# A change to a kernel

A Trainium2 kernel in raw Bass. Each change is traced through the code before it is run; then its result is given, and at the end why.

## The inputs

From the reference program:

~~~python
kernel_name = 'mk_rec_standalone_d1_rec_6c5955'
_drawn_inputs = setup_inputs
def setup_inputs(seed: int = 0):
    np.random.seed(seed)
    _w = jnp.asarray
    def _rec_inputs():
        import jax
        import jax.numpy as jnp
        _rk = jax.random.key(seed)
        r_x = -0.000611745 + 1.00059 * jax.random.normal(jax.random.fold_in(_rk, 1), (1024, 39, 16), jnp.float32)
        return r_x
    r_x = _rec_inputs()
    def _L0_rec_setup():
        import jax, jax.numpy as jnp
        import numpy as np
        F0 = 39
        CIN_SIZES = [128, 128, 128]
        B, D = (4096, 16)
        def _cin_forward(x, weights, biases):
            x0 = x
            xk = x
            fields = [F0] + CIN_SIZES
            outs = []
            for idx, s in enumerate(CIN_SIZES):
                fk = fields[idx]
                w = weights[idx].reshape(F0, fk, s)
                out = jnp.einsum('bid,bjd,ijs->bsd', x0, xk, w) + biases[idx][None, :, None]
                outs.append(out)
                xk = out
            res = jnp.concatenate(outs[1:], axis=1)
            return jnp.sum(res, axis=-1)
        key = jax.random.key(seed)
        ks = jax.random.split(key, 7)
        fields = [F0] + CIN_SIZES
        inp = {'x': jax.random.normal(ks[0], (B, F0, D), dtype=jnp.float32)}
        for i, s in enumerate(CIN_SIZES):
            m = fields[i] * F0
            inp[f'w{i}'] = jax.random.normal(ks[1 + 2 * i], (m, s), dtype=jnp.float32) * (2.0 / (m + s)) ** 0.5
            inp[f'b{i}'] = jax.random.normal(ks[2 + 2 * i], (s,), dtype=jnp.float32) * 0.02
        return inp
    _L0_rec_all = _L0_rec_setup()
    _L0_rec_in = {k: v for k, v in _L0_rec_all.items() if k in ('w0', 'b0', 'w1', 'b1', 'w2', 'b2', )}
    del _L0_rec_all
    return {
        "r_x": r_x,
        "L0_rec_w0": _L0_rec_in["w0"],
        "L0_rec_b0": _L0_rec_in["b0"],
        "L0_rec_w1": _L0_rec_in["w1"],
        "L0_rec_b1": _L0_rec_in["b1"],
        "L0_rec_w2": _L0_rec_in["w2"],
        "L0_rec_b2": _L0_rec_in["b2"],
    }
def setup_inputs(seed=0):
    import zlib
    import numpy as np
    out = dict(_drawn_inputs(seed))
    spreads = {}
    factors = {'L0_rec_b0': 3.951}
    for name, (base, spread) in spreads.items():
        noise = np.random.default_rng([zlib.crc32(name.encode()), seed]).standard_normal(out[name].shape)
        drawn = base * np.exp(spread * noise) if base else spread * noise
        out[name] = jnp.asarray(drawn.astype(out[name].dtype))
    for name, factor in factors.items():
        out[name] = (out[name] * factor).astype(out[name].dtype)
    return out
~~~

## The kernel

This version passes the check below.

~~~python
import concourse.bass as bass
from concourse import mybir
from contextlib import ExitStack
B, F, D, S = 1024, 39, 16, 128
N = B * D
CH = 1024
NCH = N // CH
HB = 512
CB = CH // D
REP = 128 // F
R3 = REP * F
SHIFTS = (F + 1) // 2
NT = -(-SHIFTS // REP)
NG = CH // 128
GB = 128 // D
FX = F + 1
PB = 2 * CB
PAIRS = NCH // 2
LOW_LAG = 2
LEAD = 4
ZR, ZHR, ZLR, XR = 5, 6, 5, 2
def rows_of(t):
    return min(REP, SHIFTS - REP * t) * F
AFTER = dict(zip((20, 22, 24, 26, 28, 30, 32), range(NT)))
SEQ = [u for i in range(F) for u in [("o1", i)] + ([("o0", AFTER[i])] if i in AFTER else [])]
U = len(SEQ)
FIELD = [SEQ.index(("o1", i)) for i in range(F)]
TILE = [SEQ.index(("o0", t)) for t in range(NT)]
ALL = range(U)
DVE_LOW = [k for k in ALL if k % 5 in (0, 2)]
POOL_LOW = [k for k in ALL if k not in DVE_LOW]
def ring(size):
    short = next(k for k in range(U) if (U - k * (size - 1)) % size == 0)
    long = (U - short * (size - 1)) // size
    return [s for run in [size] * long + [size - 1] * short for s in range(run)]
ZS, ZHS, ZLS = ring(ZR), ring(ZHR), ring(ZLR)
def present(c):
    return TILE if isinstance(c, int) and c < 0 else FIELD if isinstance(c, int) and c == NCH - 1 else list(ALL)
def count(c, k, among=ALL):
    before_first = len([u for u in TILE if u in among])
    rank = len([u for u in present(c) if u in among and u <= k])
    return rank if isinstance(c, int) and c < 0 else before_first + c * len(among) + rank
def holder(slots, c, k):
    held = [u for u in present(c) if u < k and slots[u] == slots[k]]
    if held:
        return c, held[-1]
    if isinstance(c, int) and c < 0:
        return None
    held = [u for u in present(c - 1) if slots[u] == slots[k]]
    return (c - 1, held[-1]) if held else None
PE_TURN = {1: 0, 2: 1}
PE_G = {4 + g: g for g in range(NG)}
PE_LAYER2 = {12 + n: range(6 * n, min(6 * n + 6, F)) for n in range(7)}
ACT_O1 = 2
ACT_TURN = {5: 0, 6: 1}
ACT_G = {8 + g: g for g in range(NG)}
ACT_Y2 = 22
ACT_X3 = {17: 0, 21: 1}
ACT_O0 = 36
DVE_X3 = {19: 0, 23: 1}
def cin_kernel(nc: bass.Bass, xr, xt, w0, b0, w1, b1, w2, b2, out):
    f32, f32r, bf16 = mybir.dt.float32, mybir.dt.float32r, mybir.dt.bfloat16
    ALU, ACT = mybir.AluOpType, mybir.ActivationFunctionType
    ctx = ExitStack()
    with ctx:
        def sb(name, shape, dt=f32):
            return ctx.enter_context(nc.sbuf_tensor(name, shape, dt))
        def sem(name):
            return ctx.enter_context(nc.semaphore(name))
        w1h = sb("w1h", [128, F, S], f32r)
        w1l = sb("w1l", [128, F, S], f32r)
        w2s = sb("w2s", [128, F, S])
        w0h = sb("w0h", [R3, NT, S], f32r)
        w0l = sb("w0l", [R3, NT, S], f32r)
        bias = sb("bias", [128, 3])
        b2x = sb("b2x", [128, 1])
        pick = sb("pick", [R3, F, S], bf16)
        one_hot = sb("one_hot", [R3, F])
        minus = sb("minus", [R3, 2])
        ident = sb("ident", [128, 128])
        ones = sb("ones", [128, NG])
        xa = sb("xa", [R3, CH])
        xs = sb("xs", [R3, XR, CH])
        x3 = sb("x3", [R3, 2, CH], bf16)
        o0 = sb("o0", [128, 2, CH])
        z = sb("z", [128, ZR, CH])
        zh = sb("zh", [128, ZHR, CH], f32r)
        zl = sb("zl", [128, ZLR, CH], f32r)
        o1 = sb("o1", [128, CH])
        o1t = sb("o1t", [128, NG, 128])
        rest = o1[0:R3, :]
        part = o1t[0:R3, 0:NG // 2, :].rearrange("p g j -> p (g j)").bitcast(bf16)
        xd = sb("xd", [128, NG, GB, FX])
        gs = sb("gs", [128, FX, PB])
        y2 = sb("y2", [128, PB])
        w1raw = gs[:, 0:F, 0:S]
        w0a = o0[0:R3, 1, 0:NT * S].rearrange("p (t s) -> p t s", t=NT)
        w0b = z[0:R3, ZR - 1, 0:NT * S].rearrange("p (t s) -> p t s", t=NT)
        xb_p = [ctx.enter_context(nc.psum_tensor(f"xb{i}", [128, CH], f32)) for i in range(2)]
        o1_p = ctx.enter_context(nc.psum_tensor("o1_p", [128, CH], f32))
        misc = ctx.enter_context(nc.psum_tensor("misc", [128, 2, HB], f32))
        w1_in = [sem(f"w1_in{q}") for q in range(3)]
        w2_in, w0_in, bias_in = sem("w2_in"), sem("w0_in"), sem("bias_in")
        ones_in, xa_in, xd_in = sem("ones_in"), sem("xa_in"), sem("xd_in")
        xs_in = [sem(f"xs_in{k}") for k in range(XR)]
        zeroed, consts, picks, ones_set = sem("zeroed"), sem("consts"), sem("picks"), sem("ones_set")
        w0_folded = sem("w0_folded")
        w0_ready, w1h_ready, w1l_ready, b2_ready = sem("w0_ready"), sem("w1h_ready"), sem("w1l_ready"), sem("b2_ready")
        part_ready, rest_ready, x3_ready = sem("part_ready"), sem("rest_ready"), sem("x3_ready")
        o0_ready = sem("o0_ready")
        xb_ready, z_ready, zh_ready = sem("xb_ready"), sem("z_ready"), sem("zh_ready")
        low_dve, low_pool, unit_used = sem("low_dve"), sem("low_pool"), sem("unit_used")
        half_summed, o1_ready, turned, o1t_ready = sem("half_summed"), sem("o1_ready"), sem("turned"), sem("o1t_ready")
        gs_free = sem("gs_free")
        g_summed, g_ready, y2_summed, y2_ready = sem("g_summed"), sem("g_ready"), sem("y2_summed"), sem("y2_ready")
        stored = sem("stored")
        def chunks(eng, chunk):
            chunk(0, 0, None)
            with eng.Fori(0, PAIRS - 1) as p:
                chunk(2 * p + 1, 1, p)
                chunk(2 * p + 2, 0, p)
            chunk(NCH - 1, 1, PAIRS - 1)
        def await_unit(eng, sem_, unit, among=ALL):
            if unit is not None:
                eng.wait_ge(sem_, count(*unit, among))
        def await_low(eng, unit):
            if unit is not None:
                on_dve = unit[1] in DVE_LOW
                await_unit(eng, low_dve if on_dve else low_pool, unit, DVE_LOW if on_dve else POOL_LOW)
        def first(c):
            return isinstance(c, int) and c == 0
        def last(c):
            return isinstance(c, int) and c == NCH - 1
        def make_low(eng, c, k, done):
            p = rows(k)
            await_unit(eng, zh_ready, (c, k))
            await_unit(eng, unit_used, holder(ZLS, c, k))
            eng.tensor_tensor(zl[0:p, ZLS[k], :], z[0:p, ZS[k], :], zh[0:p, ZHS[k], :].bitcast(f32),
                              ALU.subtract).then_inc(done, 1)
        def rows(k):
            return 128 if SEQ[k][0] == "o1" else rows_of(SEQ[k][1])
        block = ctx.enter_context(nc.Block())
        @block.sync
        def _(sp):
            def load_xa(c):
                if not first(c):
                    await_unit(sp, z_ready, (c - 2, TILE[-1]))
                for r in range(REP):
                    sp.dma_start(xa[F * r:F * r + F, :], xr[0:F, bass.ds(c * CH, CH)]).then_inc(xa_in, 16)
            def load_shifts(c, tiles):
                for t in tiles:
                    user = (c - 1, TILE[t - XR]) if t >= XR else \
                        None if first(c) else (c - 2, TILE[max(u for u in range(NT) if u % XR == t)])
                    await_unit(sp, z_ready, user)
                    for r in range(rows_of(t) // F):
                        k = REP * t + r
                        sp.dma_start(xs[F * r:F * r + F, t % XR, :], xr[k:k + F, bass.ds(c * CH, CH)])\
                          .then_inc(xs_in[t % XR], 16)
            def load_diagonal(c):
                if not first(c):
                    sp.wait_ge(g_summed, c * NG)
                src = xt[bass.ds(c * CH, CH), :].rearrange("(g b d) f -> b d g f", g=NG, b=GB)
                for b in range(GB):
                    sp.dma_start(xd[D * b:D * b + D, :, b, 0:F], src[b]).then_inc(xd_in, 16)
            def store(pair):
                sp.wait_ge(g_ready, (pair + 1) * 2 * NG)
                sp.dma_start(out[0:S, bass.ds(pair * PB, PB)], gs[:, F, :]).then_inc(stored, 16)
                sp.wait_ge(y2_ready, pair + 1)
                sp.dma_start(out[S:2 * S, bass.ds(pair * PB, PB)], y2[:, :]).then_inc(stored, 16)
                sp.wait_ge(stored, (pair + 1) * 32)
                sp.sem_inc(gs_free, 1)
            def step(c):
                if not last(c):
                    load_xa(c + 1)
                    load_shifts(c + 1, range(XR))
                load_diagonal(c)
                if not last(c):
                    load_shifts(c + 1, range(XR, NT))
            load_xa(0)
            load_shifts(0, range(XR))
            for q in range(3):
                sp.dma_start(w1raw[:, 13 * q:13 * q + 13, :],
                             w1[13 * 128 * q:13 * 128 * (q + 1), :].rearrange("(i j) s -> j i s", j=128))\
                  .then_inc(w1_in[q], 16)
            load_shifts(0, range(XR, NT))
            sp.wait_ge(ones_set, 2)
            with nc.allow_non_contiguous_dma(reason="single ones, once"):
                for b in range(GB):
                    sp.dma_start(xd[D * b:D * b + D, :, b, F:FX], ones[0:D, :]).then_inc(ones_in, 16)
            step(0)
            with sp.Fori(0, PAIRS - 1) as p:
                step(2 * p + 1)
                step(2 * p + 2)
                store(p)
            step(NCH - 1)
            store(PAIRS - 1)
            sp.wait_ge(stored, NCH * 16)
        @block.gpsimd
        def _(pool):
            pool.memset(w0b, 0.0).then_inc(zeroed, 1)
            pool.memset(ones[:, :], 1.0).then_inc(ones_set, 1)
            pool.memset(xd[:, :, :, :], 0.0).then_inc(ones_set, 1)
            pool.memset(ident[:, :], 0.0).then_inc(consts, 1)
            pool.memset(one_hot[:, :], 0.0).then_inc(consts, 1)
            pool.memset(minus[:, :], -1.0).then_inc(consts, 1)
            pool.wait_ge(consts, 3)
            for r in range(REP):
                pool.affine_select(out=one_hot[:, :], in_=one_hot[:, :], compare_op=ALU.not_equal, fill=1.0,
                                   base=-F * r, pattern=[[-1, F]], channel_multiplier=1).then_inc(consts, 1)
                pool.wait_ge(consts, 4 + r)
            for r in range(2):
                pool.affine_select(out=minus[:, r:r + 1], in_=minus[:, r:r + 1], compare_op=ALU.is_ge, fill=0.0,
                                   base=-F * (r + 1), pattern=[[0, 1]], channel_multiplier=1).then_inc(consts, 1)
            pool.affine_select(out=ident[:, :], in_=ident[:, :], compare_op=ALU.not_equal, fill=1.0,
                               base=0, pattern=[[-1, 128]], channel_multiplier=1).then_inc(consts, 1)
            def chunk(c, par, pair):
                for k in present(c):
                    if k in POOL_LOW:
                        make_low(pool, c, k, low_pool)
            chunk(-1, 1, None)
            chunks(pool, chunk)
        @block.scalar
        def _(act):
            act.wait_ge(zeroed, 1)
            for w, dst in ((w0[0], w0a), (w0[1], w0b)):
                for r in range(REP):
                    k = r if r or dst is w0a else REP
                    act.dma_start(dst[F * r:F * r + F, k // REP:k // REP + len(range(k, SHIFTS, REP)), :],
                                  w[:, k:SHIFTS:REP, :]).then_inc(w0_in, 16)
            with nc.allow_non_contiguous_dma(reason="short bias columns"):
                for k, b in enumerate((b0, b1, b2)):
                    act.dma_start(bias[:, k:k + 1], b.rearrange("(s a) -> s a", a=1)).then_inc(bias_in, 16)
            act.dma_start(w2s[:, :, :], w2.rearrange("(i j) s -> j i s", j=128)).then_inc(w2_in, 16)
            def take_part(c, k):
                if k == 0:
                    act.wait_ge(xa_in, (c + 1) * 16 * REP)
                    act.activation(part, xa[:, :], ACT.Copy).then_inc(part_ready, 1)
                else:
                    act.wait_ge(rest_ready, c + 1)
                    act.activation(part, rest, ACT.Copy).then_inc(part_ready, 1)
            def finish_o0(c, par):
                await_unit(act, unit_used, (c - 1, TILE[-1]))
                for h in range(2):
                    act.activation(o0[:, par, h * HB:(h + 1) * HB], misc[:, h, :], ACT.Identity,
                                   bias=bias[:, 0:1]).then_inc(o0_ready, 1)
            def finish_o1(c):
                for h in range(2):
                    if h == 0:
                        act.wait_ge(half_summed, c + 1)
                    else:
                        await_unit(act, unit_used, (c, FIELD[-1]))
                    act.activation(o1[:, h * HB:(h + 1) * HB], o1_p[:, h * HB:(h + 1) * HB], ACT.Identity,
                                   bias=bias[:, 1:2]).then_inc(o1_ready, 1)
            def copy_turned(c, h):
                act.wait_ge(turned, 2 * c + h + 1)
                act.activation(o1t[:, 4 * h:4 * h + 4, :].rearrange("p g j -> p (g j)"), misc[:, h, :],
                               ACT.Copy).then_inc(o1t_ready, 1)
            def copy_g(c, par, pair, g):
                if g == 0 and par == 0:
                    act.wait_ge(gs_free, pair + 1)
                act.wait_ge(g_summed, c * NG + g + 1)
                at = par * CB + g * GB
                act.activation(gs[:, :, at:at + GB], misc[:, g % 2, 0:GB * FX].rearrange("p (b f) -> p f b", b=GB),
                               ACT.Copy).then_inc(g_ready, 1)
            def finish_y2(pair):
                act.wait_ge(y2_summed, pair + 1)
                act.activation(y2[:, :], misc[:, 0, 0:PB], ACT.Identity, bias=b2x[:, 0:1]).then_inc(y2_ready, 1)
            def chunk(c, par, pair):
                for k in present(c):
                    p = rows(k)
                    await_unit(act, z_ready, (c, k))
                    await_unit(act, unit_used, holder(ZHS, c, k))
                    act.activation(zh[0:p, ZHS[k], :], z[0:p, ZS[k], :], ACT.Copy).then_inc(zh_ready, 1)
                    what, i = SEQ[k]
                    if what == "o0":
                        continue
                    if not first(c):
                        if i == ACT_O1:
                            finish_o1(c - 1)
                        if i in ACT_TURN:
                            copy_turned(c - 1, ACT_TURN[i])
                        if i in ACT_G:
                            copy_g(c - 1, 1 - par, pair, ACT_G[i])
                        if i == ACT_Y2 and par == 0:
                            finish_y2(pair)
                    if not last(c):
                        if i in ACT_X3:
                            take_part(c + 1, ACT_X3[i])
                        if i == ACT_O0:
                            finish_o0(c + 1, 1 - par)
            take_part(0, 0)
            take_part(0, 1)
            chunk(-1, 1, None)
            for q in range(3):
                act.wait_ge(w1_in[q], 16)
                act.activation(w1h[:, 13 * q:13 * q + 13, :], w1raw[:, 13 * q:13 * q + 13, :], ACT.Copy)\
                   .then_inc(w1h_ready, 1)
                if q == 0:
                    act.wait_ge(bias_in, 48)
                    finish_o0(0, 0)
            chunks(act, chunk)
            finish_o1(NCH - 1)
            for h in range(2):
                copy_turned(NCH - 1, h)
            for g in range(NG):
                copy_g(NCH - 1, 1, PAIRS - 1, g)
            finish_y2(PAIRS - 1)
        @block.vector
        def _(dve):
            def make_rest(c):
                if first(c):
                    dve.wait_ge(consts, 4 + REP + 1)
                dve.wait_ge(part_ready, 2 * c + 1)
                dve.scalar_tensor_tensor(out=rest, in0=part, scalar=minus[:, 0:1], in1=xa[:, :],
                                         op0=ALU.mult, op1=ALU.add).then_inc(rest_ready, 1)
            def make_x3(c, par):
                dve.wait_ge(part_ready, 2 * c + 2)
                dve.scalar_tensor_tensor(out=x3[:, par, :], in0=part, scalar=minus[:, 1:2], in1=rest,
                                         op0=ALU.mult, op1=ALU.add).then_inc(x3_ready, 1)
            def make_pairs(c, k):
                t = SEQ[k][1]
                p = rows_of(t)
                held = [u for u in range(NT) if u % XR == t % XR]
                loads = [16 * (rows_of(u) // F) for u in held]
                dve.wait_ge(xs_in[t % XR], (c + 1) * sum(loads) + sum(loads[:held.index(t) + 1]))
                if t == 0:
                    dve.wait_ge(xa_in, (c + 2) * 16 * REP)
                dve.tensor_tensor(z[0:p, ZS[k], :], xs[0:p, t % XR, :], xa[0:p, :], ALU.mult).then_inc(z_ready, 1)
            def make_product(c, par, k):
                i = SEQ[k][1]
                dve.wait_ge(xb_ready, c * F + i + 1)
                if i == 0:
                    dve.wait_ge(o0_ready, 2 * c + 2)
                dve.tensor_tensor(z[:, ZS[k], :], xb_p[(i + par) % 2][:, :], o0[:, par, :], ALU.mult)\
                   .then_inc(z_ready, 1)
            def chunk(c, par, pair):
                now = present(c)
                for n, k in enumerate(now + [None] * LOW_LAG):
                    if k is not None:
                        user = holder(ZS, c, k)
                        await_unit(dve, zh_ready, user)
                        await_low(dve, user)
                        make_product(c, par, k) if SEQ[k][0] == "o1" else make_pairs(c, k)
                    if n >= LOW_LAG and now[n - LOW_LAG] in DVE_LOW:
                        make_low(dve, c, now[n - LOW_LAG], low_dve)
                    if k is not None and SEQ[k][0] == "o1" and SEQ[k][1] in DVE_X3 and not last(c):
                        if DVE_X3[SEQ[k][1]] == 0:
                            make_rest(c + 1)
                        else:
                            make_x3(c + 1, 1 - par)
            make_rest(0)
            make_x3(0, 0)
            dve.wait_ge(w0_in, 16 * 2 * REP)
            ends = [(0, NT - 1, R3), (NT - 1, NT, rows_of(NT - 1))]
            for n, (a, b, p) in enumerate(ends):
                dve.tensor_tensor(w0a[0:p, a:b, :], w0a[0:p, a:b, :], w0b[0:p, a:b, :], ALU.add).then_inc(w0_folded, 1)
            for n, (a, b, p) in enumerate(ends):
                dve.wait_ge(w0_folded, n + 1)
                dve.tensor_copy(w0h[0:p, a:b, :], w0a[0:p, a:b, :]).then_inc(w0_ready, 1)
            for n, (a, b, p) in enumerate(ends):
                dve.wait_ge(w0_ready, n + 1)
                dve.tensor_tensor(w0l[0:p, a:b, :], w0a[0:p, a:b, :], w0h[0:p, a:b, :].bitcast(f32),
                                  ALU.subtract).then_inc(w0_ready, 1)
            chunk(-1, 1, None)
            dve.wait_ge(consts, 4 + REP)
            dve.tensor_copy(pick[:, :, :], one_hot[:, :].unsqueeze(2).broadcast_to([R3, F, S])).then_inc(picks, 1)
            dve.wait_ge(bias_in, 48)
            dve.tensor_scalar(b2x[:, :], bias[:, 2:3], float(D), None, ALU.mult).then_inc(b2_ready, 1)
            for q in range(3):
                dve.wait_ge(w1h_ready, q + 1)
                dve.tensor_tensor(w1l[:, 13 * q:13 * q + 13, :], w1raw[:, 13 * q:13 * q + 13, :],
                                  w1h[:, 13 * q:13 * q + 13, :].bitcast(f32), ALU.subtract).then_inc(w1l_ready, 1)
            dve.wait_ge(w1l_ready, 3)
            dve.sem_inc(gs_free, 1)
            chunks(dve, chunk)
        @block.tensor
        def _(pe):
            def spread(c, par, i):
                if i == 0:
                    pe.wait_ge(x3_ready, c + 1)
                user = (c, FIELD[i - 2]) if i >= 2 else None if first(c) else (c - 1, FIELD[i - 2])
                await_unit(pe, z_ready, user)
                for h in range(2):
                    mm = pe.matmul(xb_p[(i + par) % 2][:, h * HB:(h + 1) * HB], pick[:, i, :],
                                   x3[:, par, h * HB:(h + 1) * HB], start=True, stop=True)
                mm.then_inc(xb_ready, 1)
            def products(c, k, acc, wh, wl, start, stop, halves_apart=False):
                p = rows(k)
                at = [slice(h * HB, (h + 1) * HB) for h in range(2)]
                await_unit(pe, zh_ready, (c, k))
                def high(h):
                    if k == 0 and not first(c):
                        pe.wait_ge(o1_ready, 2 * c - 1 + h)
                    pe.matmul(acc[h], wh, zh[0:p, ZHS[k], at[h]], start=start, stop=False)
                    pe.matmul(acc[h], wl, zh[0:p, ZHS[k], at[h]], start=False, stop=False)
                def low(h):
                    return pe.matmul(acc[h], wh, zl[0:p, ZLS[k], at[h]], start=False, stop=stop)
                high(0)
                if halves_apart:
                    await_low(pe, (c, k))
                    low(0).then_inc(half_summed, 1)
                    high(1)
                else:
                    high(1)
                    await_low(pe, (c, k))
                    low(0)
                low(1).then_inc(unit_used, 1)
            def layer1(c, i):
                if first(c) and i % 13 == 0:
                    pe.wait_ge(w1l_ready, i // 13 + 1)
                products(c, FIELD[i], [o1_p[:, 0:HB], o1_p[:, HB:CH]], w1h[:, i, :], w1l[:, i, :],
                         i == 0, i == F - 1, halves_apart=(i == F - 1))
            def layer0(c, par, pair, t):
                p = rows_of(t)
                if t == 0 and pair is not None:
                    if par == 0:
                        pe.wait_ge(y2_ready, pair + 1)
                    pe.wait_ge(g_ready, c * NG)
                products(c, TILE[t], [misc[:, 0, :], misc[:, 1, :]], w0h[0:p, t, :], w0l[0:p, t, :],
                         t == 0, t == NT - 1)
            def turn(c, h):
                pe.wait_ge(o1_ready, 2 * c + h + 1)
                if h == 0 and not last(c):
                    pe.wait_ge(o0_ready, 2 * c + 4)
                for g in range(4):
                    k = (4 * h + g) * 128
                    mm = pe.transpose(misc[:, h, g * 128:(g + 1) * 128], o1[:, k:k + 128], ident[:, :])
                mm.then_inc(turned, 1)
            def g_sum(c, g):
                if g == 0:
                    pe.wait_ge(o1t_ready, 2 * c + 2)
                    pe.wait_ge(xd_in, (c + 1) * 16 * GB)
                if g >= 2:
                    pe.wait_ge(g_ready, c * NG + g - 1)
                pe.matmul(misc[:, g % 2, 0:GB * FX], o1t[:, g, :], xd[:, g, :, :].rearrange("p b f -> p (b f)"),
                          start=True, stop=True).then_inc(g_summed, 1)
            def layer2(c, fields):
                if fields[0] == 0:
                    pe.wait_ge(g_ready, (c + 1) * NG)
                for i in fields:
                    mm = pe.matmul(misc[:, 0, 0:PB], w2s[:, i, :], gs[:, i, :], start=(i == 0), stop=(i == F - 1))
                if fields[-1] == F - 1:
                    mm.then_inc(y2_summed, 1)
            def chunk(c, par, pair):
                now = present(c)
                for n, k in enumerate(now):
                    before_first = isinstance(c, int) and c < 0
                    if n + LEAD < len(now) and SEQ[now[n + LEAD]][0] == "o1":
                        spread(c, par, SEQ[now[n + LEAD]][1])
                    elif n + LEAD >= len(now) and not last(c) and not before_first:
                        spread(c + 1, 1 - par, n + LEAD - len(now))
                    what, i = SEQ[k]
                    if what == "o0":
                        layer0(c, par, pair, i)
                        continue
                    layer1(c, i)
                    if not first(c):
                        if i in PE_TURN:
                            turn(c - 1, PE_TURN[i])
                        if i in PE_G:
                            g_sum(c - 1, PE_G[i])
                        if par == 0 and i in PE_LAYER2:
                            layer2(c - 1, PE_LAYER2[i])
            pe.wait_ge(w0_ready, 4)
            chunk(-1, 1, None)
            pe.wait_ge(picks, 1)
            for i in range(LEAD):
                spread(0, 0, i)
            pe.wait_ge(consts, 4 + REP + 2)
            pe.wait_ge(ones_in, 16 * GB)
            pe.wait_ge(w2_in, 16)
            chunks(pe, chunk)
            for h in range(2):
                turn(NCH - 1, h)
            for g in range(NG):
                g_sum(NCH - 1, g)
            layer2(NCH - 1, range(F))
def kernel(**inputs):
    import numpy as np
    import concourse.bacc as bacc
    from concourse.bass_utils import run_bass_kernel_spmd
    x = np.asarray(inputs["r_x"])
    by_field = np.ascontiguousarray(x.transpose(1, 0, 2).reshape(F, N))
    arrays = {
        "xr": np.concatenate([by_field, by_field[:SHIFTS]]),
        "xt": np.ascontiguousarray(x.transpose(0, 2, 1).reshape(N, F)),
    }
    w = np.asarray(inputs["L0_rec_w0"]).reshape(F, F, S)
    at, to = np.arange(F)[:, None], (np.arange(F)[:, None] + np.arange(SHIFTS)) % F
    arrays["w0"] = np.stack([w[at, to], w[to, at]])
    arrays["b0"] = np.ascontiguousarray(inputs["L0_rec_b0"])
    for k in (1, 2):
        arrays[f"w{k}"] = np.ascontiguousarray(inputs[f"L0_rec_w{k}"])
        arrays[f"b{k}"] = np.ascontiguousarray(inputs[f"L0_rec_b{k}"])
    nc = bacc.Bacc("TRN2", target_bir_lowering=False, num_devices=1)
    ap = {n: nc.dram_tensor(n, a.shape, mybir.dt.float32, kind="ExternalInput").ap() for n, a in arrays.items()}
    out = nc.dram_tensor("out", (2 * S, B), mybir.dt.float32, kind="ExternalOutput").ap()
    cin_kernel(nc, ap["xr"], ap["xt"], ap["w0"], ap["b0"], ap["w1"], ap["b1"], ap["w2"], ap["b2"], out)
    got = run_bass_kernel_spmd(nc, [arrays], core_ids=[0])
    return np.ascontiguousarray(got.results[0]["out"].T)
~~~

## The check

Each version is built for the chip and then run in the instruction-level simulator with its race detector on. The run must end, and the outputs must be finite and agree with the reference within bounds. A version can fail by a data race, a semaphore race, a deadlock, NaN or inf, wrong values, a read of memory that it has not written, or a refusal by the build. The simulator fills memory that was never written with NaN and refuses most reads of bytes that still belong to an earlier tile. The race detector takes semaphore waits and drains, with what follows from them, as order. Queue order serves between TensorE's matmuls and transposes, except in the row-tile case below; on another engine it does not order a compute instruction's write after an earlier compute instruction's read, whatever the distance. It also counts as data races, when nothing orders them, two engines on one PSUM bank and 32-partition quadrant, reads included; two matmuls from different row tiles of one tiling mode into one bank and quadrant; and two Pool instructions in which different Q7 cores both read or both write the same 16 partitions, the cores being counted from each operand's start partition. A wait on an engine's compute instruction covers its earlier compute instructions. Most reads of SBUF or PSUM bytes last written under another tensor's name are refused, padding included.

## Change 1, to the kernel above

~~~diff
--- before.py
+++ after.py
@@ -18,7 +18,7 @@
 PAIRS = NCH // 2
 LOW_LAG = 2
 LEAD = 4
-ZR, ZHR, ZLR, XR = 5, 6, 5, 2
+ZR, ZHR, ZLR, XR = 5, 6, 6, 2
 def rows_of(t):
     return min(REP, SHIFTS - REP * t) * F
 AFTER = dict(zip((20, 22, 24, 26, 28, 30, 32), range(NT)))
@@ -27,13 +27,14 @@
 FIELD = [SEQ.index(("o1", i)) for i in range(F)]
 TILE = [SEQ.index(("o0", t)) for t in range(NT)]
 ALL = range(U)
-DVE_LOW = [k for k in ALL if k % 5 in (0, 2)]
-POOL_LOW = [k for k in ALL if k not in DVE_LOW]
-def ring(size):
-    short = next(k for k in range(U) if (U - k * (size - 1)) % size == 0)
-    long = (U - short * (size - 1)) // size
-    return [s for run in [size] * long + [size - 1] * short for s in range(run)]
-ZS, ZHS, ZLS = ring(ZR), ring(ZHR), ring(ZLR)
+DVE_LOW = FIELD[0::3]
+POOL_LOW = [k for k in FIELD if k not in DVE_LOW]
+def ring(size, units):
+    n = len(units)
+    short = next(k for k in range(n) if (n - k * (size - 1)) % size == 0)
+    long = (n - short * (size - 1)) // size
+    return dict(zip(units, (s for run in [size] * long + [size - 1] * short for s in range(run))))
+ZS, ZHS, ZLS = ring(ZR, ALL), ring(ZHR, FIELD), ring(ZLR, FIELD)
 def present(c):
     return TILE if isinstance(c, int) and c < 0 else FIELD if isinstance(c, int) and c == NCH - 1 else list(ALL)
 def count(c, k, among=ALL):
@@ -41,12 +42,12 @@
     rank = len([u for u in present(c) if u in among and u <= k])
     return rank if isinstance(c, int) and c < 0 else before_first + c * len(among) + rank
 def holder(slots, c, k):
-    held = [u for u in present(c) if u < k and slots[u] == slots[k]]
+    held = [u for u in present(c) if u < k and slots.get(u) == slots[k]]
     if held:
         return c, held[-1]
     if isinstance(c, int) and c < 0:
         return None
-    held = [u for u in present(c - 1) if slots[u] == slots[k]]
+    held = [u for u in present(c - 1) if slots.get(u) == slots[k]]
     return (c - 1, held[-1]) if held else None
 PE_TURN = {1: 0, 2: 1}
 PE_G = {4 + g: g for g in range(NG)}
@@ -70,8 +71,7 @@
         w1h = sb("w1h", [128, F, S], f32r)
         w1l = sb("w1l", [128, F, S], f32r)
         w2s = sb("w2s", [128, F, S])
-        w0h = sb("w0h", [R3, NT, S], f32r)
-        w0l = sb("w0l", [R3, NT, S], f32r)
+        w0s = sb("w0s", [R3, NT, S])
         bias = sb("bias", [128, 3])
         b2x = sb("b2x", [128, 1])
         pick = sb("pick", [R3, F, S], bf16)
@@ -94,7 +94,6 @@
         gs = sb("gs", [128, FX, PB])
         y2 = sb("y2", [128, PB])
         w1raw = gs[:, 0:F, 0:S]
-        w0a = o0[0:R3, 1, 0:NT * S].rearrange("p (t s) -> p t s", t=NT)
         w0b = z[0:R3, ZR - 1, 0:NT * S].rearrange("p (t s) -> p t s", t=NT)
         xb_p = [ctx.enter_context(nc.psum_tensor(f"xb{i}", [128, CH], f32)) for i in range(2)]
         o1_p = ctx.enter_context(nc.psum_tensor("o1_p", [128, CH], f32))
@@ -104,7 +103,6 @@
         ones_in, xa_in, xd_in = sem("ones_in"), sem("xa_in"), sem("xd_in")
         xs_in = [sem(f"xs_in{k}") for k in range(XR)]
         zeroed, consts, picks, ones_set = sem("zeroed"), sem("consts"), sem("picks"), sem("ones_set")
-        w0_folded = sem("w0_folded")
         w0_ready, w1h_ready, w1l_ready, b2_ready = sem("w0_ready"), sem("w1h_ready"), sem("w1l_ready"), sem("b2_ready")
         part_ready, rest_ready, x3_ready = sem("part_ready"), sem("rest_ready"), sem("x3_ready")
         o0_ready = sem("o0_ready")
@@ -132,13 +130,10 @@
         def last(c):
             return isinstance(c, int) and c == NCH - 1
         def make_low(eng, c, k, done):
-            p = rows(k)
-            await_unit(eng, zh_ready, (c, k))
+            await_unit(eng, zh_ready, (c, k), FIELD)
             await_unit(eng, unit_used, holder(ZLS, c, k))
-            eng.tensor_tensor(zl[0:p, ZLS[k], :], z[0:p, ZS[k], :], zh[0:p, ZHS[k], :].bitcast(f32),
+            eng.tensor_tensor(zl[:, ZLS[k], :], z[:, ZS[k], :], zh[:, ZHS[k], :].bitcast(f32),
                               ALU.subtract).then_inc(done, 1)
-        def rows(k):
-            return 128 if SEQ[k][0] == "o1" else rows_of(SEQ[k][1])
         block = ctx.enter_context(nc.Block())
         @block.sync
         def _(sp):
@@ -214,17 +209,15 @@
             pool.affine_select(out=ident[:, :], in_=ident[:, :], compare_op=ALU.not_equal, fill=1.0,
                                base=0, pattern=[[-1, 128]], channel_multiplier=1).then_inc(consts, 1)
             def chunk(c, par, pair):
-                for k in present(c):
-                    if k in POOL_LOW:
-                        make_low(pool, c, k, low_pool)
-            chunk(-1, 1, None)
+                for k in POOL_LOW:
+                    make_low(pool, c, k, low_pool)
             chunks(pool, chunk)
         @block.scalar
         def _(act):
             act.wait_ge(zeroed, 1)
-            for w, dst in ((w0[0], w0a), (w0[1], w0b)):
+            for w, dst in ((w0[0], w0s), (w0[1], w0b)):
                 for r in range(REP):
-                    k = r if r or dst is w0a else REP
+                    k = r if r or dst is w0s else REP
                     act.dma_start(dst[F * r:F * r + F, k // REP:k // REP + len(range(k, SHIFTS, REP)), :],
                                   w[:, k:SHIFTS:REP, :]).then_inc(w0_in, 16)
             with nc.allow_non_contiguous_dma(reason="short bias columns"):
@@ -266,14 +259,10 @@
                 act.wait_ge(y2_summed, pair + 1)
                 act.activation(y2[:, :], misc[:, 0, 0:PB], ACT.Identity, bias=b2x[:, 0:1]).then_inc(y2_ready, 1)
             def chunk(c, par, pair):
-                for k in present(c):
-                    p = rows(k)
+                for i, k in enumerate(FIELD):
                     await_unit(act, z_ready, (c, k))
                     await_unit(act, unit_used, holder(ZHS, c, k))
-                    act.activation(zh[0:p, ZHS[k], :], z[0:p, ZS[k], :], ACT.Copy).then_inc(zh_ready, 1)
-                    what, i = SEQ[k]
-                    if what == "o0":
-                        continue
+                    act.activation(zh[:, ZHS[k], :], z[:, ZS[k], :], ACT.Copy).then_inc(zh_ready, 1)
                     if not first(c):
                         if i == ACT_O1:
                             finish_o1(c - 1)
@@ -290,7 +279,6 @@
                             finish_o0(c + 1, 1 - par)
             take_part(0, 0)
             take_part(0, 1)
-            chunk(-1, 1, None)
             for q in range(3):
                 act.wait_ge(w1_in[q], 16)
                 act.activation(w1h[:, 13 * q:13 * q + 13, :], w1raw[:, 13 * q:13 * q + 13, :], ACT.Copy)\
@@ -338,8 +326,11 @@
                 for n, k in enumerate(now + [None] * LOW_LAG):
                     if k is not None:
                         user = holder(ZS, c, k)
-                        await_unit(dve, zh_ready, user)
-                        await_low(dve, user)
+                        if user and user[1] in TILE:
+                            await_unit(dve, unit_used, user)
+                        elif user:
+                            await_unit(dve, zh_ready, user, FIELD)
+                            await_low(dve, user)
                         make_product(c, par, k) if SEQ[k][0] == "o1" else make_pairs(c, k)
                     if n >= LOW_LAG and now[n - LOW_LAG] in DVE_LOW:
                         make_low(dve, c, now[n - LOW_LAG], low_dve)
@@ -352,15 +343,8 @@
             make_x3(0, 0)
             dve.wait_ge(w0_in, 16 * 2 * REP)
             ends = [(0, NT - 1, R3), (NT - 1, NT, rows_of(NT - 1))]
-            for n, (a, b, p) in enumerate(ends):
-                dve.tensor_tensor(w0a[0:p, a:b, :], w0a[0:p, a:b, :], w0b[0:p, a:b, :], ALU.add).then_inc(w0_folded, 1)
-            for n, (a, b, p) in enumerate(ends):
-                dve.wait_ge(w0_folded, n + 1)
-                dve.tensor_copy(w0h[0:p, a:b, :], w0a[0:p, a:b, :]).then_inc(w0_ready, 1)
-            for n, (a, b, p) in enumerate(ends):
-                dve.wait_ge(w0_ready, n + 1)
-                dve.tensor_tensor(w0l[0:p, a:b, :], w0a[0:p, a:b, :], w0h[0:p, a:b, :].bitcast(f32),
-                                  ALU.subtract).then_inc(w0_ready, 1)
+            for a, b, p in ends:
+                dve.tensor_tensor(w0s[0:p, a:b, :], w0s[0:p, a:b, :], w0b[0:p, a:b, :], ALU.add).then_inc(w0_ready, 1)
             chunk(-1, 1, None)
             dve.wait_ge(consts, 4 + REP)
             dve.tensor_copy(pick[:, :, :], one_hot[:, :].unsqueeze(2).broadcast_to([R3, F, S])).then_inc(picks, 1)
@@ -384,19 +368,22 @@
                     mm = pe.matmul(xb_p[(i + par) % 2][:, h * HB:(h + 1) * HB], pick[:, i, :],
                                    x3[:, par, h * HB:(h + 1) * HB], start=True, stop=True)
                 mm.then_inc(xb_ready, 1)
-            def products(c, k, acc, wh, wl, start, stop, halves_apart=False):
-                p = rows(k)
+            def layer1(c, i):
+                k, start, stop = FIELD[i], i == 0, i == F - 1
+                acc = [o1_p[:, h * HB:(h + 1) * HB] for h in range(2)]
                 at = [slice(h * HB, (h + 1) * HB) for h in range(2)]
-                await_unit(pe, zh_ready, (c, k))
+                if first(c) and i % 13 == 0:
+                    pe.wait_ge(w1l_ready, i // 13 + 1)
+                await_unit(pe, zh_ready, (c, k), FIELD)
                 def high(h):
-                    if k == 0 and not first(c):
+                    if start and not first(c):
                         pe.wait_ge(o1_ready, 2 * c - 1 + h)
-                    pe.matmul(acc[h], wh, zh[0:p, ZHS[k], at[h]], start=start, stop=False)
-                    pe.matmul(acc[h], wl, zh[0:p, ZHS[k], at[h]], start=False, stop=False)
+                    pe.matmul(acc[h], w1h[:, i, :], zh[:, ZHS[k], at[h]], start=start, stop=False)
+                    pe.matmul(acc[h], w1l[:, i, :], zh[:, ZHS[k], at[h]], start=False, stop=False)
                 def low(h):
-                    return pe.matmul(acc[h], wh, zl[0:p, ZLS[k], at[h]], start=False, stop=stop)
+                    return pe.matmul(acc[h], w1h[:, i, :], zl[:, ZLS[k], at[h]], start=False, stop=stop)
                 high(0)
-                if halves_apart:
+                if stop:
                     await_low(pe, (c, k))
                     low(0).then_inc(half_summed, 1)
                     high(1)
@@ -405,19 +392,17 @@
                     await_low(pe, (c, k))
                     low(0)
                 low(1).then_inc(unit_used, 1)
-            def layer1(c, i):
-                if first(c) and i % 13 == 0:
-                    pe.wait_ge(w1l_ready, i // 13 + 1)
-                products(c, FIELD[i], [o1_p[:, 0:HB], o1_p[:, HB:CH]], w1h[:, i, :], w1l[:, i, :],
-                         i == 0, i == F - 1, halves_apart=(i == F - 1))
             def layer0(c, par, pair, t):
-                p = rows_of(t)
+                p, k = rows_of(t), TILE[t]
+                await_unit(pe, z_ready, (c, k))
                 if t == 0 and pair is not None:
                     if par == 0:
                         pe.wait_ge(y2_ready, pair + 1)
                     pe.wait_ge(g_ready, c * NG)
-                products(c, TILE[t], [misc[:, 0, :], misc[:, 1, :]], w0h[0:p, t, :], w0l[0:p, t, :],
-                         t == 0, t == NT - 1)
+                for h in range(2):
+                    mm = pe.matmul(misc[:, h, :], w0s[0:p, t, :], z[0:p, ZS[k], h * HB:(h + 1) * HB],
+                                   start=(t == 0), stop=(t == NT - 1))
+                mm.then_inc(unit_used, 1)
             def turn(c, h):
                 pe.wait_ge(o1_ready, 2 * c + h + 1)
                 if h == 0 and not last(c):
@@ -461,7 +446,7 @@
                             g_sum(c - 1, PE_G[i])
                         if par == 0 and i in PE_LAYER2:
                             layer2(c - 1, PE_LAYER2[i])
-            pe.wait_ge(w0_ready, 4)
+            pe.wait_ge(w0_ready, 2)
             chunk(-1, 1, None)
             pe.wait_ge(picks, 1)
             for i in range(LEAD):
~~~

### Trace

1. Hunks in order.
- `ZLR` 5→6: `zl` gains one slot.
- `DVE_LOW = FIELD[0::3]`, `POOL_LOW` the other fields; `ZS` covers all 46 units, `ZHS`, `ZLS` only the 39 fields.
- `holder` uses `slots.get(u)`.
- `w0h`, `w0l` give way to one fp32 `w0s`; `w0a` and `w0_folded` go.
- `make_low` counts `zh_ready` among `FIELD`, 128 rows; `rows` goes.
- Pool: loop over `POOL_LOW`, `chunk(-1)` removed.
- ACT: w0 DMA into `w0s`; loop over `FIELD`; `chunk(-1)` removed.
- DVE: slot wait is `unit_used` for a tile holder; the fold is two adds, `w0_ready` ends at 2.
- PE: `layer1` inlined; `layer0` waits `z_ready` and multiplies `w0s` by `z` into `misc`; `w0_ready` wait 4→2.

2. Space per partition, in bytes. `w1h`, `w1l`, `w2s` 59904; `w0s` 3584 (before 7168); `pick` 9984; `xa` 4096; `xs` 8192; `x3` 4096; `o0` 8192; `z` 20480; `zh` 24576; `zl` 24576 (before 20480); `o1`, `o1t` 8192; `xd` 10240; `gs` 20480; `y2`, `ident` 1024; small ones 12+4+156+8+32 = 212. Total 207828, up 512. The Trainium skill, SBUF — State Buffer, gives about 208 KiB usable, 212992 bytes, so about 5 KiB remain. It fits.

3. Indices. SEQ: fields 0..20 at k=0..20; TILE = 21, 24, 27, 30, 33, 36, 39; fields 33..38 at k=40..45. `ring(5, ALL)`: short=4, long=6; k 0..29 slot k%5, k 30..45 slot (k-30)%4. `ring(6, FIELD)`: n=39, (39-5k)%6==0 at k=3, long=4; fields 0..23 slot i%6, fields 24..38 slot (i-24)%5. Field 0 of the next chunk takes slot 0, last held by field 34. `count(c,k,FIELD)` = 39c+rank, one `zh_ready` per field: agrees. `low_dve`: 13c+rank; `low_pool`: 26c+rank; no tile is in either list, so `before_first`=0, and the last chunk holds all fields. `unit_used` and `z_ready` still count 7+46c+rank: `layer0` and `layer1` each increment once. For the first six fields `holder(ZHS, 0, k)` looks in `present(-1)` = TILE, `.get` gives None, so the result is None.

4. New operands. `layer0` uses fp32 `w0s[0:p]` and fp32 `z[0:p]`, p = 117 or 78, 512 columns into one `misc` bank, `start` at t=0 on each bank. Both operands have one dtype and start at partition 0. Row counts match `make_pairs`, which writes `z[0:p]`. `w0s` coverage: r=0 has k=0,3..18, slots 0..6; r=1 has k=1..19, slots 0..6; r=2 has k=2..17, slots 0..5. Rows 78..116 of slot 6 stay unwritten, and `ends` and `rows_of(6)`=78 read only rows 0..77 there. `w0b` is zeroed before `act.wait_ge(zeroed, 1)`. PE waits `w0_ready` 2, met by the two adds only. Values: the same sum in full fp32.

5. `w0b` lies in `z` slot 4. The fold reads it on DVE; later DVE writes slot 4. In chunk -1 the tile slots are 21→1, 24→4, 27→2, 30→0, 33→3, 36→2, 39→1. Tile 24 is the second unit written and takes slot 4. Is its write ordered after the fold's read? The waits of `make_pairs(-1, 24)`: `holder` gives None, since no earlier tile holds slot 4 and c<0; then `xs_in[1]` at 48; no `xa_in` wait, t=1. `xs_in[1]` comes from `load_shifts(0, range(XR))`, where user is None for first(c): no chain from DVE. Between tile 21 and tile 24 lies only the `make_low` test at n≥2, not reached yet.

6. The same place in the passing code. There the fold incremented `w0_folded`, and `dve.wait_ge(w0_folded, n + 1)` for n=0,1 stood on the DVE queue before the copies, so both reads of `w0b` were complete before `chunk(-1, ...)`. That wait is removed with the block, and so is `dve.wait_ge(w0_ready, n + 1)`. Now the lines run:
`dve.tensor_tensor(w0s..., w0b[0:p, a:b, :], ALU.add).then_inc(w0_ready, 1)` twice, then `chunk(-1, 1, None)`.
For k=21: holder None, `dve.wait_ge(xs_in[0], 48)`, `dve.wait_ge(xa_in, 48)`, write of slot 1. For k=24: `dve.wait_ge(xs_in[1], 48)`, write of `z[0:117, 4, 0:1024]`. The adds read `z[0:117, 4, 0:768]` and `z[0:78, 4, 768:896]`. The only waiter on `w0_ready` is PE. DVE first waits on something after PE's wait at tile 36 (`unit_used` of tile 27), too late. The check states that on an engine other than TensorE queue order does not order a compute instruction's write after an earlier compute instruction's read, whatever the distance. So the write by tile 24 and the fold's read of `w0b` are unordered: a write-after-read race on `z` slot 4, on every schedule.

7. Anything earlier? Before the fold DVE runs `make_rest(0)`, `make_x3(0, 0)`, unchanged. The DMA into `w0s` follows `zeroed` and precedes `dve.wait_ge(w0_in, 96)`: 6 DMAs × 16 = 96. Tile 21's write of slot 1 touches fresh bytes. ACT's `take_part` calls keep their waits. No fault precedes step 6.

8. Removed `chunk(-1)` on ACT. `finish_o0(0, 0)` waits `unit_used` at (-1, 39) = 7, given by `layer0`; it reads `misc` after that. The w1h copies wait `w1_in`. `w0a` is gone, so `o0[:, 1]` has no early reader. Closed by the `unit_used` wait.

9. `z` slot reuse in steady state. A tile holder: `unit_used` of that tile, attached to the last matmul; matmuls complete in order per the Trainium skill, PSUM — Partial Sum Buffer. A field holder: `zh_ready` and the low. Chunk 0, k=0, slot 0: holder (-1, 30), wait `unit_used` 4. A tile writing over a field slot, k=21 over field 16: `zh_ready` 39c+17 and its low on Pool. Both readers are covered.

10. Deadlock? DVE at unit k waits on units k-5 or k-4; their DVE lows were issued at n-2. PE's `spread` at k+4 waits `z_ready` of field i-2. Around k=30..45, with a ring of 4: DVE writing k=37 waits `unit_used` of tile 33; PE before unit 33 spreads unit 37 (field 31), needing z of field 29 (k=34), whose holder is tile 30, already done. No cycle. ACT `finish_o0(c+1)` at field 36 waits unit 39, which needs `z_ready`, `g_ready`, `y2_ready`; `finish_y2` at field 22 now comes before nothing that PE's tile 21 blocks? PE at tile 21 waits `y2_ready`; ACT reaches field 22 (k=23) after `z_ready` k=23 and `unit_used` of field 16. DVE k=23 needs the spread of field 22, issued at PE position k=19, and slot 3 from field 18. k=22 likewise. All precede tile 21, so no cycle forms.

11. Weighing. Space, counts, operand rows and liveness close. One fault stands: the removed `w0_folded` wait leaves the fold's read of `w0b` unordered against `make_pairs(-1, 24)` writing `z` slot 4 on the same engine. It is certain on every schedule and is met in the prologue. The version should fail with a data race.

Verdict before the run: it fails with a data race (chance of passing: 6 in 100).

### Result

The version failed with a data race.

~~~text
RaceCondition: Single-core race (core 0)
WRITE(z) without proper synchronization with prior op READ(z) which is DVE instruction #3, but this WRITE is only synchronized with DVE instructions through #1.
Prior Instruction I-1966 : DVE TensorTensor wait:S[w0_in]>=96 out=[dt.float32@w0s_set:[[896, 117], [1, 768]]] in=[dt.float32@w0s_set:[[896, 117], [1, 768]], dt.float32@z_set+4096:[[5120, 117], [1, 768]]] op=AluOpType.add  update:S[w0_ready]++1
[cut]
~~~

## Trying a fix

Steps 5 and 6 found this fault. DVE instruction #3 is I-1966, the first fold add, reading `w0b` at `z_set+4096`, slot 4. The repair makes DVE wait for both `w0_ready` increments before `chunk(-1, 1, None)`, so that no early `z` write precedes them.

~~~diff
--- before.py
+++ after.py
@@ -346,4 +346,5 @@
             for a, b, p in ends:
                 dve.tensor_tensor(w0s[0:p, a:b, :], w0s[0:p, a:b, :], w0b[0:p, a:b, :], ALU.add).then_inc(w0_ready, 1)
+            dve.wait_ge(w0_ready, 2)
             chunk(-1, 1, None)
             dve.wait_ge(consts, 4 + REP)
~~~

Both adds increment `w0_ready` ahead of the new wait, so it can be met and it covers both reads of `w0b` before tile 24 writes slot 4. No count or space total changes, and PE's wait for 2 stands. Later reuse of `z`, `zh` and `zl` is covered by `unit_used`, `zh_ready` and the low counts. The remaining risk is a second fault hidden behind this one, such as a wrong count at a chunk boundary. Chance of passing: 92 in 100.

The patched version passed the check.

The run confirms that the wait orders both adds before the first `z` write of `chunk(-1, 1, None)`; the patched version was not run on a chip. The patch cures the fault. The wait also holds back tile 21's write of slot 1, which touches no byte of `w0b`; a wait placed just before tile 24's write would be enough. The rest of the change stands.

## Why change 1 failed

The check's own rule decides: off TensorE, queue order does not order a compute instruction's write after an earlier compute instruction's read, whatever the distance. In the passing kernel `dve.wait_ge(w0_folded, n + 1)` protected the same `w0b` line.

Harm on a chip is not settled (not run). The Trainium skill, VectorE: DVE Perf Modes, measures stale same-engine read-after-write, which one intervening op removed; the hazard here is a write after a read.

The trace in hindsight. The trace's verdict was right. Steps 5 and 6 decided it. One detail of step 10 is false, without effect on the verdict: DVE does not always wait on unit k-5 or k-4. Slot 4 of `z` is not used after k=29, so from chunk 1 on k=4 waits on unit 29 of the chunk before, and in chunk -1 tile 36 waits on tile 27, as step 6 itself says. Those holders are older, so no cycle follows. Step 2's 207828 bytes recount; the build accepting the kernel settles the space doubt. The trace named no second fault. The patched version keeps the ring slots and counts of steps 3, 9 and 10 and adds one wait in the prologue, so its pass settles those counts and step 10's loosely argued liveness, in the simulator alone.

To carry over. When a change shortens a setup block and drops its same-engine waits, list each staging view that block read. Find the first later write to those bytes and the wait that orders it after the read.
